# A change to a kernel

A Trainium2 kernel in raw Bass. Each change is traced through the code before it is run; then its result is given, and at the end why.

## The inputs

From the reference program:

~~~python
kernel_name = 'mk_hybrid_d1_jaxref_r8_6e7c26'
~~~

The reference program's inputs, by name, type and shape:

~~~text
L0_attn_a_x: float32 [32, 256, 128]
L0_attn_a_Wq: float32 [128, 128]
L0_attn_a_bq: float32 [128]
L0_attn_a_Wk: float32 [128, 128]
L0_attn_a_bk: float32 [128]
L0_attn_a_Wv: float32 [128, 128]
L0_attn_a_bv: float32 [128]
L0_attn_a_Wo: float32 [128, 128]
L0_attn_a_bo: float32 [128]
L0_attn_b_w_q: float32 [128, 128]
L0_attn_b_s_q: float32 []
L0_attn_b_b_q: float32 [128]
L0_attn_b_w_k: float32 [128, 128]
L0_attn_b_s_k: float32 []
L0_attn_b_b_k: float32 [128]
L0_attn_b_w_v: float32 [128, 128]
L0_attn_b_s_v: float32 []
L0_attn_b_b_v: float32 [128]
L0_attn_b_w_o: float32 [128, 128]
L0_attn_b_s_o: float32 []
L0_attn_b_b_o: float32 [128]
L0_ffn_W: float32 [128, 128]
L0_ffn_b: float32 [128]
L0_ffn_lora_down: float32 [4, 100]
L0_ffn_lora_up: float32 [50, 4]
L0_ffn_down_aux: float32 [100, 128]
L0_ffn_up_aux: float32 [128, 50]
~~~

## The kernel

This version passes the check below.

~~~python
import concourse.bass as bass
from concourse import mybir
from contextlib import ExitStack
TURNS, HALF = 64, 32
T, C, H, D = 256, 128, 16, 8
TT = T // 128
TERMS = [(0, 0), (0, 1), (0, 2), (1, 0), (1, 1), (2, 0)]
TERM_RUNS = [(0, 3), (1, 2), (2, 1)]
KMAX = 72
KALL = 74
SLOTS = H // 2
LN_EPS = 1e-5
FIRST, LAST = -5, TURNS + 3
UNROLL = 4
SEGMENTS = [(FIRST, 12, False), (7, 20, True), (27, 12, False), (39, 20, True), (59, 9, False)]
assert SEGMENTS[-1][0] + SEGMENTS[-1][1] - 1 == LAST
ST_BANK = [0, 1, 2] * 5 + [1]
ST_BEFORE = [max(j for j in range(-H, h) if ST_BANK[j % H] == ST_BANK[h]) for h in range(H)]
class Step:
    def __init__(self, c, i=None):
        self.c, self.i = c, i
    def has(self, off):
        return 0 <= self.c + off < TURNS
    def second(self, off):
        return self.c + off >= HALF
    def ring(self, off, size):
        return (self.c + off) % size
    def lin(self, per, off, extra=0):
        base = per * (self.c + off) + extra
        return base if self.i is None else self.i * (UNROLL * per) + base
def reach(eng, sem, n, per, off, extra=0):
    if per * (n.c + off) + extra > 0:
        eng.wait_ge(sem, n.lin(per, off, extra))
def reach_all(eng, n, *targets):
    values = [(sem, n.lin(per, off, extra)) for sem, per, off, extra in targets if per * (n.c + off) + extra > 0]
    if n.i is not None:
        values = [(sem, eng.to_reg(value)) for sem, value in values]
    for sem, value in values:
        eng.wait_ge(sem, value)
def steps(eng, body):
    for first, count, looped in SEGMENTS:
        if looped:
            with eng.Fori(0, count // UNROLL) as i:
                for u in range(UNROLL):
                    body(Step(first + u, i))
        else:
            for c in range(first, first + count):
                body(Step(c))
PACKS = {
    "pack_first": [("ident", 128, 128), ("wqT0", 128, 128), ("wkT0", 128, 128), ("cols0", 128, 3), ("cols1", 128, 3),
                   ("lo_downT", 100, 4), ("aux_down", 100, 128), ("lo_upT", 4, 50), ("aux_upT", 50, 128),
                   ("wfT", 128, 128)],
    "pack_second": [("cos_t", 128, 512), ("sin_t", 128, 512), ("wqT1", 128, 128), ("wkT1", 128, 128)]
                   + [(f"{w}{a}{r}", 128, 128) for a in range(2)
                      for w, r in (("wvT", ""), ("woT", ""), ("woP", 0), ("woP", 1))],
    "pack_rows": [("bo0", 128, 128), ("bo1", 128, 128), ("bf", 128, 128), ("scal", 128, 4)],
}
def build(nc, io, out):
    F32, BF16 = mybir.dt.float32, mybir.dt.bfloat16
    ALU, ACT, AX = mybir.AluOpType, mybir.ActivationFunctionType, mybir.AxisListType.X
    ctx = ExitStack()
    with ctx:
        def sb(name, shape, dt=F32):
            return ctx.enter_context(nc.sbuf_tensor(name, shape, dt))
        def sem(name):
            return ctx.enter_context(nc.semaphore(name))
        mid = nc.dram_tensor("mid", [HALF, T, C], F32, kind="Internal").ap()
        parts_dram = nc.dram_tensor("parts_dram", [2, 3, 2, 128, T], BF16, kind="Internal").ap()
        rsum_dram = nc.dram_tensor("rsum_dram", [128, 32], F32, kind="Internal").ap()
        packed = {}
        for name, fields in PACKS.items():
            tile = sb(name, [128, sum(width for _, _, width in fields)])
            at = 0
            for field, rows, width in fields:
                packed[field] = tile[0:rows, at:at + width]
                at += width
            packed[name] = tile[:, :]
        ident, wfT = packed["ident"], packed["wfT"]
        cos_t, sin_t = (packed[f].rearrange("p (w t) -> p w t", w=2) for f in ("cos_t", "sin_t"))
        wqT, wkT, wvT, woT, cols, bo_rows = ([packed[f"{f}{a}"] for a in range(2)]
                                             for f in ("wqT", "wkT", "wvT", "woT", "cols", "bo"))
        woP = [[packed[f"woP{a}{r}"] for r in range(2)] for a in range(2)]
        bf_rows, scal = packed["bf"], packed["scal"]
        lo_downT, aux_down, lo_upT, aux_upT = (packed[f] for f in ("lo_downT", "aux_down", "lo_upT", "aux_upT"))
        bv_rep = sb("bv_rep", [128, 2, 128])
        lo1 = sb("lo1", [4, 128])
        lo2 = sb("lo2", [50, 128])
        half_neg = sb("half_neg", [128, TT])
        xa = sb("xa", [128, 2, 2, TT, C])
        xr = sb("xr", [128, 2, 2, TT, C])
        x2 = sb("x2", [128, 2, 2, TT, C])
        xn = sb("xn", [128, TT, C])
        xnT = sb("xnT", [128, 4, T])
        qk_raw = sb("qk_raw", [128, 2, T])
        qk_swap = sb("qk_swap", [128, 2, T])
        qk_cos = sb("qk_cos", [128, 2, T])
        qk = sb("qk", [128, 2, 2, T])
        rest = sb("rest", [128, 2, T])
        part = sb("part", [128, 3, 2, T], BF16)
        qs = sb("qs", [KALL + 22, 4, H, T], BF16)
        ks = sb("ks", [KALL + 22, 4, H, T], BF16)
        mx = sb("mx", [128, 2, TT, H])
        mrow = sb("mrow", [H, 2, 2, T], BF16)
        vpad = sb("vpad", [128, 2, TT, 2, 8, 32])
        pt = sb("pt", [128, 4, 4, TT, T])
        o_sb = sb("o_sb", [128, 2, 2, T])
        rs = sb("rs", [128, 32])
        rinv = sb("rinv", [128, 32])
        rb = sb("rb", [128, 2, T])
        ctxn = sb("ctxn", [128, 2, T])
        xb = sb("xb", [128, TT, C])
        x1 = sb("x1", [128, TT, C])
        x1b = sb("x1b", [128, TT, C])
        x1n = sb("x1n", [128, TT, C])
        x1nT = sb("x1nT", [128, T])
        st1 = sb("st1", [128, TT, 6])
        mv1 = sb("mv1", [128, TT, 2])
        ve1 = sb("ve1", [128, TT])
        rstd1 = sb("rstd1", [128, TT])
        st2 = sb("st2", [128, TT, 6])
        mv2 = sb("mv2", [128, TT, 2])
        ve2 = sb("ve2", [128, TT])
        rstd2 = sb("rstd2", [128, TT])
        ps_st = ctx.enter_context(nc.psum_tensor("ps_st", [128, 3, TT, T], F32))
        ps_mx = ctx.enter_context(nc.psum_tensor("ps_mx", [128, 2, TT, T], F32))
        ps_pv = ctx.enter_context(nc.psum_tensor("ps_pv", [128, 2, T], F32))
        ps_small = ctx.enter_context(nc.psum_tensor("ps_small", [128, 2, 512], F32))
        consts_in, fill_in = sem("consts_in"), sem("fill_in")
        setup_pe, setup_dve, setup_pool = sem("setup_pe"), sem("setup_dve"), sem("setup_pool")
        xa_in = sem("xa_in")
        xr_in = sem("xr_in")
        x2_out = sem("x2_out")
        parts_out = sem("parts_out")
        stacks_in = sem("stacks_in")
        mrows_in = sem("mrows_in")
        rsum_in = sem("rsum_in")
        rinv_out = sem("rinv_out")
        rb_in = sem("rb_in")
        aggr1, aggr2 = sem("aggr1"), sem("aggr2")
        stats1, ve1_ok, rstd1_ok, xn_ok = sem("stats1"), sem("ve1_ok"), sem("rstd1_ok"), sem("xn_ok")
        xnT_ps, xnT_ok = sem("xnT_ps"), sem("xnT_ok")
        qk_ps, qk_ok, rope_a, rope_ok = sem("qk_ps"), sem("qk_ok"), sem("rope_a"), sem("rope_ok")
        part1_ok, part2_ok, rest_ok, parts_ok = sem("part1_ok"), sem("part2_ok"), sem("rest_ok"), sem("parts_ok")
        v_ps, v_ok = sem("v_ps"), sem("v_ok")
        mx_ps = sem("mx_ps")
        mx_ok = sem("mx_ok")
        mrow_ps, mrow1_ok, mrow2_ok = sem("mrow_ps"), sem("mrow1_ok"), sem("mrow2_ok")
        st_ps = sem("st_ps")
        exp_ok = sem("exp_ok")
        pv_ps = sem("pv_ps")
        o_ok, rinv_ok, norm_ok = sem("o_ok"), sem("rinv_ok"), sem("norm_ok")
        y_ps, xb_ok, x1_ok, x1b_ok = sem("y_ps"), sem("xb_ok"), sem("x1_ok"), sem("x1b_ok")
        stats2, ve2_ok, rstd2_ok, x1n_ok = sem("stats2"), sem("ve2_ok"), sem("rstd2_ok"), sem("x1n_ok")
        x1nT_ps, x1nT_ok = sem("x1nT_ps"), sem("x1nT_ok")
        z_ps, x2_ok = sem("z_ps"), sem("x2_ok")
        SMALL = {"xnT": (4, xnT_ok), "mrow": (1, mrow2_ok), "qk": (4, qk_ok), "x1nT": (-3, x1nT_ok),
                 "y": (-2, x1_ok), "v": (1, v_ok), "z": (-3, x2_ok)}
        ORDER = list(SMALL)
        def small(n, name, later=0):
            return ps_small[:, (n.c - later + ORDER.index(name)) % 2]
        def small_bank_free(eng, n, name):
            for at in range(ORDER.index(name) - 2, -3 * len(ORDER), -2):
                off, reader = SMALL[ORDER[at % len(ORDER)]]
                off += at // len(ORDER)
                if n.has(off):
                    return reach(eng, reader, n, 1, off + 1)
        block = ctx.enter_context(nc.Block())
        N_CONST = 16 * len(PACKS)
        N_FIXED = 10
        def pair_of(tensor, n, off):
            view = tensor.rearrange("(g two) (i p) c -> p g two i c", two=2, p=128)
            base = (n.c + off) // 2 % (HALF // 2)
            if n.i is None:
                return view[:, base]
            return view[:, bass.ds(n.i * (UNROLL // 2) + base, 1)].rearrange("p g two i c -> p (g two) i c")
        @block.sync
        def _(sp):
            sp.dma_start(xa[:, 0], pair_of(io["x"], Step(FIRST), -FIRST)).then_inc(xa_in, 16)
            sp.dma_start(packed["pack_first"], io["pack_first"]).then_inc(consts_in, 16)
            sp.dma_start(packed["pack_rows"], io["pack_rows"].partition_broadcast(128)).then_inc(consts_in, 16)
            rows = KALL - 48
            for stack, value in ((qs, 0), (ks, 1)):
                sp.dma_start(stack[48:KALL], io["fill"][value].partition_broadcast(rows)
                             .unsqueeze(1).broadcast_to((rows, 4, H * T))).then_inc(fill_in, 16)
            sp.dma_start(packed["pack_second"], io["pack_second"]).then_inc(consts_in, 16)
            def load_x(n, off, to, done):
                sp.dma_start(to[:, (n.c + off) // 2 % 2], pair_of(mid if n.second(off) else io["x"], n, off)
                             ).then_inc(done, 16)
            def step(n):
                load_xa, load_xr = n.c % 2 and n.has(5) and n.c > FIRST, n.c % 2 and n.has(-1)
                store = n.c % 2 and n.has(-4)
                waits = []
                if n.has(1):
                    waits += [(mrows_in, 32, 1, 0), (mrow1_ok, 1, 2, 0), (mrow2_ok, 1, 2, 0)]
                if load_xa:
                    waits += [(xa_in, 8, 5, 0), (xn_ok, 1, 3, 0)]
                    if n.second(5):
                        waits += [(x2_out, 8, 7 - HALF, 0)]
                if load_xr:
                    waits += [(xr_in, 8, -1, 0), (xb_ok, 1, -3, 0)]
                reach_all(sp, n, *waits)
                if n.has(1):
                    for i in range(2):
                        sp.dma_start(qs[KMAX + i:KMAX + i + 1, n.ring(1, 4)], mrow[:, n.ring(1, 2), i]
                                     ).then_inc(mrows_in, 16)
                if load_xa:
                    load_x(n, 5, xa, xa_in)
                if load_xr:
                    load_x(n, -1, xr, xr_in)
                waits = []
                if n.has(-1):
                    waits += [(rsum_in, 32, -1, 0), (o_ok, 1, 0, 0), (rinv_ok, 1, -1, 0)]
                if store:
                    waits += [(x2_out, 8, -5, 0), (x2_ok, 1, -3, 0)]
                reach_all(sp, n, *waits)
                if n.has(-1):
                    for i in range(2):
                        sp.dma_start(rs[64 * i:64 * i + 64, :], o_sb[16 + i:128:32, n.ring(-1, 2)]
                                     ).then_inc(rsum_in, 16)
                if store:
                    sp.dma_start(pair_of(out if n.second(-4) else mid, n, -5), x2[:, (n.c - 5) // 2 % 2]
                                 ).then_inc(x2_out, 16)
                if n.has(3):
                    reach_all(sp, n, (parts_ok, 1, 4, 0), (stacks_in, 96, 3, 0))
                    sp.dma_start(parts_dram[n.ring(3, 2)].rearrange("s w p t -> p (s w) t"),
                                 part[:, :, :, :].rearrange("p s w t -> p (s w) t")).then_inc(parts_out, 16)
                    reach_all(sp, n,
                              (parts_out, 16, 4, 0),
                              (st_ps, 16, 0, 0))
                    src = parts_dram[n.ring(3, 2)].rearrange("s w (d h) t -> s w d (h t)", d=D)
                    row = 0
                    for a, many in TERM_RUNS:
                        q_src = src[a:a + 1, 0].broadcast_to((many, D, H * T))
                        sp.dma_start(qs[row:row + many * D, n.ring(3, 4)], q_src).then_inc(stacks_in, 16)
                        sp.dma_start(ks[row:row + many * D, n.ring(3, 4)], src[0:many, 1]).then_inc(stacks_in, 16)
                        row += many * D
                if n.has(-1):
                    reach_all(sp, n, (rinv_ok, 1, 0, 0), (rb_in, 32, -1, 0))
                    sp.dma_start(rsum_dram, rinv[:, :]).then_inc(rinv_out, 16)
                    reach_all(sp, n, (rinv_out, 16, 0, 0), (norm_ok, 1, -1, 0))
                    back = rsum_dram.rearrange("(i j c) n -> i j (c n)", i=2, j=4)
                    for i in range(2):
                        sp.dma_start(rb[i:128:2], back[i].unsqueeze(1).broadcast_to((4, 16, 512))
                                     ).then_inc(rb_in, 16)
            steps(sp, step)
            sp.wait_ge(x2_out, 8 * TURNS)
        @block.gpsimd
        def _(pool):
            fixed = [(half_neg[:, :], -0.5), (vpad[:, :, :, :, :, :], 0.0)]
            fixed += [(vpad[:, ring, s, i, :, 16 + i:32:2], 1.0)
                      for i in range(2) for ring in range(2) for s in range(TT)]
            assert len(fixed) == N_FIXED
            for done, (place, value) in enumerate(fixed):
                nc.gpsimd.memset(place, value).then_inc(setup_pool, 1)
                pool.wait_ge(setup_pool, done + 1)
            pool.wait_ge(setup_dve, 5)
            def step(n):
                if n.has(-3):
                    reach(pool, ve2_ok, n, 1, -2)
                    nc.gpsimd.tensor_tensor(rstd2[:, :], ve2[:, :], half_neg[:, :], ALU.pow).then_inc(rstd2_ok, 1)
                if n.has(3):
                    now = qk[:, n.ring(3, 2)]
                    reach(pool, part1_ok, n, 1, 4)
                    nc.gpsimd.tensor_tensor(part[:, 1], now, part[:, 0], ALU.subtract)
                    nc.gpsimd.tensor_tensor(rest[:, :, :], now, part[:, 0], ALU.subtract).then_inc(rest_ok, 1)
                    reach(pool, rest_ok, n, 1, 4)
                    nc.gpsimd.tensor_tensor(part[:, 2], rest[:, :, :], part[:, 1], ALU.subtract).then_inc(parts_ok, 1)
                if n.has(-2):
                    reach(pool, rb_in, n, 32, -1)
                    reach(pool, y_ps, n, 1, -2)
                    nc.gpsimd.tensor_tensor(ctxn[:, :, :], o_sb[:, n.ring(-2, 2)], rb[:, :, :], ALU.mult
                                            ).then_inc(norm_ok, 1)
                    if n.c % 2 == 0:
                        reach(pool, xr_in, n, 8, 0)
                    reach(pool, x1_ok, n, 1, -2)
                    bias = bo_rows[int(n.second(-2))].unsqueeze(1).broadcast_to((128, TT, C))
                    nc.gpsimd.tensor_tensor(xb[:, :, :], xr[:, (n.c - 2) // 2 % 2, n.c % 2], bias, ALU.add
                                            ).then_inc(xb_ok, 1)
                if n.has(-3):
                    reach(pool, x2_ok, n, 1, -3)
                    nc.gpsimd.tensor_tensor(x1b[:, :, :], x1[:, :, :],
                                            bf_rows.unsqueeze(1).broadcast_to((128, TT, C)), ALU.add
                                            ).then_inc(x1b_ok, 1)
                if n.has(5):
                    reach(pool, ve1_ok, n, 1, 6)
                    nc.gpsimd.tensor_tensor(rstd1[:, :], ve1[:, :], half_neg[:, :], ALU.pow).then_inc(rstd1_ok, 1)
                if n.has(4) and not n.second(4):
                    reach(pool, qk_ok, n, 1, 5)
                    nc.gpsimd.tensor_tensor(qk_cos[:, :, :], qk_raw[:, :, :], cos_t, ALU.mult)
                    nc.gpsimd.tensor_tensor(qk_swap[:, :, :], qk_swap[:, :, :], sin_t, ALU.mult).then_inc(rope_a, 1)
                    reach(pool, rope_a, n, 1, 5)
                    nc.gpsimd.tensor_tensor(qk[:, n.ring(4, 2)], qk_cos[:, :, :], qk_swap[:, :, :], ALU.add
                                            ).then_inc(rope_ok, 1)
            steps(pool, step)
        @block.scalar
        def _(act):
            act.wait_ge(consts_in, N_CONST)
            act.wait_ge(setup_pool, N_FIXED)
            act.wait_ge(setup_dve, 5)
            def qk_out(n, w, half):
                src = small(n, "qk")[:, w * T:(w + 1) * T]
                if n.second(4):
                    return nc.scalar.activation(qk[:, n.ring(4, 2), w], src, ACT.Identity, scale=scal[:, w:w + 1],
                                                bias=cols[1][:, w:w + 1])
                if half == 0:
                    return nc.scalar.activation(qk_raw[:, w], src, ACT.Identity, bias=cols[0][:, w:w + 1])
                to, of = (slice(0, 64), slice(64, 128)) if half == 1 else (slice(64, 128), slice(0, 64))
                return nc.scalar.activation(qk_swap[to, w], src[of], ACT.Identity, bias=cols[0][of, w:w + 1])
            def step(n):
                for h in range(H):
                    if n.has(0):
                        u = h // 4
                        act.wait_ge(st_ps, n.lin(16, 0, h + 1))
                        if h % 4 == 0:
                            reach(act, pv_ps, n, 4, -1, u + 1)
                        nc.scalar.activation(pt[:, u, h % 4], ps_st[:, ST_BANK[h]], ACT.Exp,
                                             scale=float(D) ** -0.5).then_inc(exp_ok, 1)
                    if h == 1 and n.has(4):
                        reach(act, xnT_ps, n, 1, 5)
                        reach(act, v_ps, n, 1, 1)
                        nc.scalar.activation(xnT[:, n.ring(4, 4)], small(n, "xnT")[:, 0:T], ACT.Copy
                                             ).then_inc(xnT_ok, 1)
                    if h == 3 and n.has(1):
                        reach(act, mrow_ps, n, 1, 2)
                        reach(act, mrows_in, n, 32, 0)
                        nc.scalar.activation(mrow[:, n.ring(1, 2), 0], small(n, "mrow")[0:H, 0:T], ACT.Copy
                                             ).then_inc(mrow1_ok, 1)
                    if h == 4 and n.has(-1):
                        reach(act, pv_ps, n, 4, 0)
                        reach(act, norm_ok, n, 1, -2)
                        nc.scalar.activation(o_sb[:, n.ring(-1, 2)], ps_pv[:, :, :], ACT.Copy).then_inc(o_ok, 1)
                    if n.has(4) and n.second(4) and h == 5:
                        reach(act, qk_ps, n, 1, 5)
                        reach(act, parts_ok, n, 1, 3)
                        qk_out(n, 0, 0)
                        qk_out(n, 1, 0).then_inc(qk_ok, 1)
                    if n.has(4) and not n.second(4) and h in (5, 6, 8):
                        if h == 5:
                            reach(act, qk_ps, n, 1, 5)
                            reach(act, rope_ok, n, 1, 4)
                        lot = (5, 6, 8).index(h)
                        qk_out(n, 0, lot)
                        last = qk_out(n, 1, lot)
                        if lot == 2:
                            last.then_inc(qk_ok, 1)
                    if h == 7 and n.has(-3):
                        reach(act, x1nT_ps, n, 1, -2)
                        reach(act, z_ps, n, 1, -3)
                        nc.scalar.activation(x1nT[:, :], small(n, "x1nT")[:, 0:T], ACT.Copy).then_inc(x1nT_ok, 1)
                    if h == 13 and n.has(1):
                        reach(act, v_ps, n, 1, 2)
                        reach(act, pv_ps, n, 4, 0)
                        scale = scal[:, 2:3] if n.second(1) else 1.0
                        src = small(n, "v")[:, 0:TT * C].rearrange("p (s i h d) -> p s i h d", s=TT, i=2, h=8)
                        for i in range(2):
                            last = nc.scalar.activation(vpad[:, n.ring(1, 2), :, i, :, i:16:2], src[:, :, i],
                                                        ACT.Identity, scale=scale)
                        last.then_inc(v_ok, 1)
            steps(act, step)
        @block.vector
        def _(dve):
            dve.wait_ge(consts_in, N_CONST)
            dve.wait_ge(setup_pe, 1)
            nc.vector.tensor_copy(lo1[:, :], ps_small[0:4, 0, 0:128]).then_inc(setup_dve, 1)
            for a in range(2):
                nc.vector.tensor_copy(bv_rep[:, a], cols[a][:, 2:3].broadcast_to((128, 128)))
            dve.wait_ge(setup_pe, 2)
            nc.vector.tensor_copy(lo2[:, :], ps_small[0:50, 0, 0:128]).then_inc(setup_dve, 1)
            dve.wait_ge(setup_pe, 3)
            nc.vector.tensor_tensor(wfT, ps_small[:, 0, 0:128], wfT, ALU.add).then_inc(setup_dve, 1)
            dve.wait_ge(setup_pe, 4)
            nc.vector.tensor_tensor(bo_rows[0], ps_small[:, 0, 0:128], bo_rows[0], ALU.add).then_inc(setup_dve, 1)
            nc.vector.scalar_tensor_tensor(bo_rows[1], ps_small[:, 0, 128:256], scal[:, 3:4], bo_rows[1],
                                           ALU.mult, ALU.add).then_inc(setup_dve, 1)
            def statistics(x, stat, done):
                for i in range(TT):
                    last = nc.vector.bn_stats(stat[:, i, :], x[:, i, :])
                last.then_inc(done, 1)
            def variance(stat, mv, ve, n, off, stats_sem, aggr_sem, ve_sem):
                for i in range(TT):
                    last = nc.vector.bn_aggr(mv[:, i, :], stat[:, i, :])
                last.then_inc(aggr_sem, 1)
                reach(dve, aggr_sem, n, 1, off, 1)
                nc.vector.tensor_scalar(ve[:, :], mv[:, :, 1], LN_EPS, None, ALU.add).then_inc(ve_sem, 1)
            def tiles(bank):
                return bank[:, 0:TT * C].rearrange("p (i c) -> p i c", i=TT)
            def step(n):
                xa_now = xa[:, (n.c + 5) // 2 % 2, (n.c + 5) % 2]
                for h in range(H):
                    if h == 9 and n.has(5):
                        reach(dve, stats1, n, 1, 6)
                    if h == 15 and n.has(-2):
                        reach(dve, stats2, n, 1, -1)
                    if n.has(2):
                        if h == 0:
                            reach(dve, mrow_ps, n, 1, 1)
                        dve.wait_ge(mx_ps, n.lin(16, 2, h + 1))
                        nc.vector.tensor_reduce(mx[:, n.ring(2, 2), :, h], ps_mx[:, h % 2], AX, ALU.max,
                                                negate=True).then_inc(mx_ok, 1)
                    if h == 0 and n.has(-4):
                        reach(dve, x1b_ok, n, 1, -3)
                        reach(dve, z_ps, n, 1, -3)
                        if n.c % 2 == 0:
                            reach(dve, x2_out, n, 8, -6)
                        nc.vector.tensor_tensor(x2[:, (n.c - 4) // 2 % 2, n.c % 2], tiles(small(n, "z", 1)),
                                                x1b[:, :, :], ALU.add).then_inc(x2_ok, 1)
                    if h == 0 and n.has(3):
                        if n.second(3):
                            reach(dve, qk_ok, n, 1, 4)
                        else:
                            reach(dve, rope_ok, n, 1, 4)
                        reach(dve, parts_out, n, 16, 3)
                        nc.vector.tensor_copy(part[:, 0], qk[:, n.ring(3, 2)]).then_inc(part1_ok, 1)
                    if h == 2 and n.has(-3):
                        reach(dve, rstd2_ok, n, 1, -2)
                        reach(dve, x1nT_ps, n, 1, -3)
                        for i in range(TT):
                            last = nc.vector.tensor_scalar(x1n[:, i], x1[:, i], mv2[:, i, 0:1], rstd2[:, i:i + 1],
                                                           ALU.subtract, ALU.mult)
                        last.then_inc(x1n_ok, 1)
                    if h == 4 and n.has(1):
                        reach(dve, mrow1_ok, n, 1, 2)
                        nc.vector.tensor_tensor(mrow[:, n.ring(1, 2), 1], small(n, "mrow")[0:H, 0:T],
                                                mrow[:, n.ring(1, 2), 0], ALU.subtract).then_inc(mrow2_ok, 1)
                    if h == 7 and n.has(5):
                        if n.c % 2:
                            reach(dve, xa_in, n, 8, 7)
                        statistics(xa_now, st1, stats1)
                    if h == 9 and n.has(5):
                        variance(st1, mv1, ve1, n, 5, stats1, aggr1, ve1_ok)
                    if h == 10 and n.has(-1):
                        reach(dve, rsum_in, n, 32, 0)
                        reach(dve, rinv_out, n, 16, -1)
                        nc.vector.reciprocal(rinv[:, :], rs[:, :]).then_inc(rinv_ok, 1)
                    if h == 12 and n.has(-2):
                        reach(dve, y_ps, n, 1, -1)
                        reach(dve, xb_ok, n, 1, -1)
                        reach(dve, x1b_ok, n, 1, -2)
                        y = tiles(small(n, "y"))
                        if n.second(-2):
                            nc.vector.scalar_tensor_tensor(x1[:, :, :], y, scal[:, 3:4], xb[:, :, :],
                                                           ALU.mult, ALU.add).then_inc(x1_ok, 1)
                        else:
                            nc.vector.tensor_tensor(x1[:, :, :], y, xb[:, :, :], ALU.add).then_inc(x1_ok, 1)
                    if h == 13 and n.has(-2):
                        reach(dve, x1_ok, n, 1, -1)
                        statistics(x1, st2, stats2)
                    if h == 14 and n.has(5):
                        reach(dve, rstd1_ok, n, 1, 6)
                        reach(dve, xnT_ps, n, 1, 5)
                        for i in range(TT):
                            last = nc.vector.tensor_scalar(xn[:, i], xa_now[:, i], mv1[:, i, 0:1], rstd1[:, i:i + 1],
                                                           ALU.subtract, ALU.mult)
                        last.then_inc(xn_ok, 1)
                    if h == 15 and n.has(-2):
                        variance(st2, mv2, ve2, n, -2, stats2, aggr2, ve2_ok)
            steps(dve, step)
        @block.tensor
        def _(pe):
            mm = nc.tensor.matmul
            pe.wait_ge(consts_in, N_CONST)
            mm(ps_small[0:4, 0, 0:128], lo_downT, aux_down, start=True, stop=True).then_inc(setup_pe, 1)
            pe.wait_ge(setup_dve, 1)
            mm(ps_small[0:50, 0, 0:128], lo_upT, lo1[:, :], start=True, stop=True).then_inc(setup_pe, 1)
            pe.wait_ge(setup_dve, 2)
            mm(ps_small[:, 0, 0:128], lo2[:, :], aux_upT, start=True, stop=True).then_inc(setup_pe, 1)
            pe.wait_ge(setup_dve, 3)
            for a in range(2):
                last = mm(ps_small[:, 0, a * 128:a * 128 + 128], bv_rep[:, a], woT[a], start=True, stop=True)
            last.then_inc(setup_pe, 1)
            pe.wait_ge(setup_dve, 5)
            pe.wait_ge(fill_in, 32)
            pe.wait_ge(setup_pool, N_FIXED)
            def key_major_scores(n, h):
                if h == 0:
                    reach(pe, mrows_in, n, 32, 1)
                reach(pe, exp_ok, n, 16, 0, ST_BEFORE[h] + 1)
                r = n.ring(0, 4)
                for s in range(TT):
                    last = mm(ps_st[:, ST_BANK[h], s], ks[0:KALL, r, h, s * 128:s * 128 + 128],
                              qs[0:KALL, r, h, :], start=True, stop=True)
                last.then_inc(st_ps, 1)
            def token_major_scores(n, h):
                if h == 0:
                    reach(pe, stacks_in, n, 96, 3)
                r = n.ring(2, 4)
                reach(pe, mx_ok, n, 16, 2, h - 1)
                for i in range(TT):
                    last = mm(ps_mx[:, h % 2, i], qs[0:KMAX, r, h, i * 128:i * 128 + 128],
                              ks[0:KMAX, r, h, :], start=True, stop=True)
                last.then_inc(mx_ps, 1)
            def times_v(n, off, u, s):
                i, r = u % 2, u // 2
                if s == 0:
                    reach(pe, exp_ok, n, 16, off, 4 * u + 4)
                    if u == 0:
                        reach(pe, v_ok, n, 1, off + 1)
                        reach(pe, o_ok, n, 1, off)
                for j in range(4):
                    last = mm(ps_pv[32 * j:32 * j + 32, r], vpad[:, n.ring(off, 2), s, i, r * 4 + j, :],
                              pt[:, u, j, s], start=(i == 0 and s == 0), stop=(i == 1 and s == 1))
                if s == 1:
                    last.then_inc(pv_ps, 1)
            def small_product(n, name):
                off, _ = SMALL[name]
                if not n.has(off):
                    return
                bank, a = small(n, name), int(n.second(off))
                small_bank_free(pe, n, name)
                if name == "xnT":
                    reach(pe, xn_ok, n, 1, 5)
                    for i in range(TT):
                        last = nc.tensor.transpose(bank[:, i * 128:i * 128 + 128], xn[:, i], ident)
                    last.then_inc(xnT_ps, 1)
                if name == "mrow":
                    reach(pe, mx_ok, n, 16, 2)
                    for i in range(TT):
                        last = nc.tensor.transpose(bank[0:H, i * 128:i * 128 + 128], mx[:, n.ring(1, 2), i, :], ident)
                    last.then_inc(mrow_ps, 1)
                if name == "qk":
                    reach(pe, xnT_ok, n, 1, 5)
                    for w, weight in enumerate((wqT, wkT)):
                        last = mm(bank[:, w * T:(w + 1) * T], weight[a], xnT[:, n.ring(4, 4)], start=True, stop=True)
                    last.then_inc(qk_ps, 1)
                if name == "x1nT":
                    reach(pe, x1n_ok, n, 1, -2)
                    for i in range(TT):
                        last = nc.tensor.transpose(bank[:, i * 128:i * 128 + 128], x1n[:, i], ident)
                    last.then_inc(x1nT_ps, 1)
                if name == "y":
                    reach(pe, norm_ok, n, 1, -1)
                    for i in range(TT):
                        for r in range(2):
                            last = mm(bank[:, i * C:i * C + C], ctxn[:, r, i * 128:i * 128 + 128], woP[a][r],
                                      start=(r == 0), stop=(r == 1))
                    last.then_inc(y_ps, 1)
                if name == "v":
                    for i in range(TT):
                        last = mm(bank[:, i * C:i * C + C], xnT[:, n.ring(1, 4), i * 128:i * 128 + 128], wvT[a],
                                  start=True, stop=True)
                    last.then_inc(v_ps, 1)
                if name == "z":
                    reach(pe, x1nT_ok, n, 1, -2)
                    for i in range(TT):
                        last = mm(bank[:, i * C:i * C + C], x1nT[:, i * 128:i * 128 + 128], wfT,
                                  start=True, stop=True)
                    last.then_inc(z_ps, 1)
            AT_SLOT = {0: "xnT", 1: "mrow", 2: "qk", 3: "x1nT", 5: "y", 6: "v", 7: "z"}
            def step(n):
                for k in range(SLOTS):
                    for h in (2 * k, 2 * k + 1):
                        if n.has(0):
                            key_major_scores(n, h)
                        if h % 2 == 0 and k in AT_SLOT:
                            small_product(n, AT_SLOT[k])
                        if n.has(2):
                            token_major_scores(n, h)
                    if k >= 2 and n.has(0):
                        times_v(n, 0, (k - 2) // 2, k % 2)
                    if k < 2 and n.has(-1):
                        times_v(n, -1, 3, k)
            steps(pe, step)
def kernel(**inputs):
    import numpy as np
    import concourse.bacc as bacc
    from concourse.bass_utils import run_bass_kernel_spmd
    g = {k: np.asarray(v) for k, v in inputs.items()}
    a, b, f = "L0_attn_a_", "L0_attn_b_", "L0_ffn_"
    names = [(a + "Wq", a + "Wk", a + "Wv", a + "Wo", a + "bq", a + "bk", a + "bv", a + "bo"),
             (b + "w_q", b + "w_k", b + "w_v", b + "w_o", b + "b_q", b + "b_k", b + "b_v", b + "b_o")]
    qk_order = np.array([8 * h + d for d in range(8) for h in range(16)])
    head = lambda i, r, j: 4 * (2 * r + i) + j
    v_order = np.array([8 * head(i, r, j) + d for i in range(2) for r in range(2) for j in range(4) for d in range(8)])
    inv_freq = (1.0 / 10000.0 ** (np.arange(0, 8, 2, dtype=np.float32) / 8)).astype(np.float32)
    angle = np.arange(256, dtype=np.float32)[None, :] * inv_freq[:, None]
    cos_t = np.repeat(np.cos(angle), 16, axis=0)
    sin_t = np.repeat(np.sin(angle), 16, axis=0)
    cos_t = np.concatenate([cos_t, cos_t]).astype(np.float32)
    sin_t = np.concatenate([-sin_t, sin_t]).astype(np.float32)
    fields = {
        "ident": np.eye(128, dtype=np.float32),
        "cos_t": np.concatenate([cos_t, cos_t], axis=1), "sin_t": np.concatenate([sin_t, sin_t], axis=1),
        "wfT": g[f + "W"].T, "lo_downT": g[f + "lora_down"].T, "aux_down": g[f + "down_aux"],
        "lo_upT": g[f + "lora_up"].T, "aux_upT": g[f + "up_aux"].T, "bf": g[f + "b"],
        "scal": np.stack([g[b + "s_q"], g[b + "s_k"], g[b + "s_v"], g[b + "s_o"]]).reshape(4),
    }
    for n, (wq, wk, wv, wo, bq, bk, bv, bo) in enumerate(names):
        fields[f"wqT{n}"] = g[wq][qk_order].T
        fields[f"wkT{n}"] = g[wk][qk_order].T
        fields[f"wvT{n}"] = g[wv][v_order].T
        fields[f"woT{n}"] = g[wo].T
        fields[f"cols{n}"] = np.stack([g[bq][qk_order], g[bk][qk_order], g[bv]], axis=1)
        fields[f"bo{n}"] = g[bo]
        for r in range(2):
            padded = np.zeros((128, 128), np.float32)
            for i in range(2):
                for j in range(4):
                    padded[32 * j + i:32 * j + 16:2] = g[wo].T[8 * head(i, r, j):8 * head(i, r, j) + 8]
            fields[f"woP{n}{r}"] = padded
    arrays = {"x": g[a + "x"],
              "fill": np.stack([np.zeros(H * T), np.ones(H * T)]).astype(mybir.dt.np(mybir.dt.bfloat16))}
    for name, pack in PACKS.items():
        if name == "pack_rows":
            arrays[name] = np.concatenate([fields[field] for field, _, _ in pack])
            continue
        tile = np.zeros((128, sum(width for _, _, width in pack)), np.float32)
        at = 0
        for field, rows, width in pack:
            tile[0:rows, at:at + width] = fields[field]
            at += width
        arrays[name] = tile
    arrays = {f"in_{k}": np.ascontiguousarray(v) for k, v in arrays.items()}
    nc = bacc.Bacc("TRN2", target_bir_lowering=False, num_devices=1)
    io = {k[3:]: nc.dram_tensor(k, v.shape, mybir.dt.from_np(v.dtype), kind="ExternalInput").ap()
          for k, v in arrays.items()}
    out = nc.dram_tensor("out", (32, 256, 128), mybir.dt.float32, kind="ExternalOutput").ap()
    build(nc, io, out)
    r = run_bass_kernel_spmd(nc, [arrays], core_ids=[0])
    return r.results[0]["out"]
~~~

## The check

Each version is built for the chip and then run in the instruction-level simulator with its race detector on. The run must end, and the outputs must be finite and agree with the reference within bounds. A version can fail by a data race, a semaphore race, a deadlock, NaN or inf, wrong values, a read of memory that it has not written, or a refusal by the build. The simulator fills memory that was never written with NaN and refuses most reads of bytes that still belong to an earlier tile.

## Change 1, to the kernel above

~~~diff
--- before.py
+++ after.py
@@ -12,7 +12,7 @@
 LN_EPS = 1e-5
 FIRST, LAST = -5, TURNS + 3
 UNROLL = 4
-SEGMENTS = [(FIRST, 12, False), (7, 20, True), (27, 12, False), (39, 20, True), (59, 9, False)]
+SEGMENTS = [(FIRST, 11, False), (6, 20, True), (26, 11, False), (37, 20, True), (57, 11, False)]
 assert SEGMENTS[-1][0] + SEGMENTS[-1][1] - 1 == LAST
 ST_BANK = [0, 1, 2] * 5 + [1]
 ST_BEFORE = [max(j for j in range(-H, h) if ST_BANK[j % H] == ST_BANK[h]) for h in range(H)]
@@ -140,7 +140,7 @@
         stats1, ve1_ok, rstd1_ok, xn_ok = sem("stats1"), sem("ve1_ok"), sem("rstd1_ok"), sem("xn_ok")
         xnT_ps, xnT_ok = sem("xnT_ps"), sem("xnT_ok")
         qk_ps, qk_ok, rope_a, rope_ok = sem("qk_ps"), sem("qk_ok"), sem("rope_a"), sem("rope_ok")
-        part1_ok, part2_ok, rest_ok, parts_ok = sem("part1_ok"), sem("part2_ok"), sem("rest_ok"), sem("parts_ok")
+        rest_ok, parts_ok = sem("rest_ok"), sem("parts_ok")
         v_ps, v_ok = sem("v_ps"), sem("v_ok")
         mx_ps = sem("mx_ps")
         mx_ok = sem("mx_ok")
@@ -187,15 +187,19 @@
                 sp.dma_start(to[:, (n.c + off) // 2 % 2], pair_of(mid if n.second(off) else io["x"], n, off)
                              ).then_inc(done, 16)
             def step(n):
-                load_xa, load_xr = n.c % 2 and n.has(5) and n.c > FIRST, n.c % 2 and n.has(-1)
+                load_xa, load_xr = n.c % 2 == 0 and n.has(6), n.c % 2 and n.has(-1)
                 store = n.c % 2 and n.has(-4)
                 waits = []
+                if n.has(3):
+                    reach_all(sp, n, (parts_ok, 1, 4, 0), (stacks_in, 96, 3, 0))
+                    sp.dma_start(parts_dram[n.ring(3, 2)].rearrange("s w p t -> p (s w) t"),
+                                 part[:, :, :, :].rearrange("p s w t -> p (s w) t")).then_inc(parts_out, 16)
                 if n.has(1):
                     waits += [(mrows_in, 32, 1, 0), (mrow1_ok, 1, 2, 0), (mrow2_ok, 1, 2, 0)]
                 if load_xa:
-                    waits += [(xa_in, 8, 5, 0), (xn_ok, 1, 3, 0)]
-                    if n.second(5):
-                        waits += [(x2_out, 8, 7 - HALF, 0)]
+                    waits += [(xa_in, 8, 6, 0), (xn_ok, 1, 4, 0)]
+                    if n.second(6):
+                        waits += [(x2_out, 8, 8 - HALF, 0)]
                 if load_xr:
                     waits += [(xr_in, 8, -1, 0), (xb_ok, 1, -3, 0)]
                 reach_all(sp, n, *waits)
@@ -204,12 +208,12 @@
                         sp.dma_start(qs[KMAX + i:KMAX + i + 1, n.ring(1, 4)], mrow[:, n.ring(1, 2), i]
                                      ).then_inc(mrows_in, 16)
                 if load_xa:
-                    load_x(n, 5, xa, xa_in)
+                    load_x(n, 6, xa, xa_in)
                 if load_xr:
                     load_x(n, -1, xr, xr_in)
                 waits = []
                 if n.has(-1):
-                    waits += [(rsum_in, 32, -1, 0), (o_ok, 1, 0, 0), (rinv_ok, 1, -1, 0)]
+                    waits += [(rsum_in, 32, -1, 0), (o_ok, 2, 0, 0), (rinv_ok, 1, -1, 0)]
                 if store:
                     waits += [(x2_out, 8, -5, 0), (x2_ok, 1, -3, 0)]
                 reach_all(sp, n, *waits)
@@ -221,9 +225,6 @@
                     sp.dma_start(pair_of(out if n.second(-4) else mid, n, -5), x2[:, (n.c - 5) // 2 % 2]
                                  ).then_inc(x2_out, 16)
                 if n.has(3):
-                    reach_all(sp, n, (parts_ok, 1, 4, 0), (stacks_in, 96, 3, 0))
-                    sp.dma_start(parts_dram[n.ring(3, 2)].rearrange("s w p t -> p (s w) t"),
-                                 part[:, :, :, :].rearrange("p s w t -> p (s w) t")).then_inc(parts_out, 16)
                     reach_all(sp, n,
                               (parts_out, 16, 4, 0),
                               (st_ps, 16, 0, 0))
@@ -260,7 +261,10 @@
                     nc.gpsimd.tensor_tensor(rstd2[:, :], ve2[:, :], half_neg[:, :], ALU.pow).then_inc(rstd2_ok, 1)
                 if n.has(3):
                     now = qk[:, n.ring(3, 2)]
-                    reach(pool, part1_ok, n, 1, 4)
+                    if n.second(3):
+                        reach(pool, qk_ok, n, 1, 4)
+                    else:
+                        reach(pool, rope_ok, n, 1, 4)
                     nc.gpsimd.tensor_tensor(part[:, 1], now, part[:, 0], ALU.subtract)
                     nc.gpsimd.tensor_tensor(rest[:, :, :], now, part[:, 0], ALU.subtract).then_inc(rest_ok, 1)
                     reach(pool, rest_ok, n, 1, 4)
@@ -289,7 +293,9 @@
                     nc.gpsimd.tensor_tensor(qk_cos[:, :, :], qk_raw[:, :, :], cos_t, ALU.mult)
                     nc.gpsimd.tensor_tensor(qk_swap[:, :, :], qk_swap[:, :, :], sin_t, ALU.mult).then_inc(rope_a, 1)
                     reach(pool, rope_a, n, 1, 5)
-                    nc.gpsimd.tensor_tensor(qk[:, n.ring(4, 2)], qk_cos[:, :, :], qk_swap[:, :, :], ALU.add
+                    nc.gpsimd.tensor_tensor(qk[:, n.ring(4, 2)], qk_cos[:, :, :], qk_swap[:, :, :], ALU.add)
+                    reach(pool, parts_out, n, 16, 4)
+                    nc.gpsimd.tensor_tensor(part[:, 0], qk_cos[:, :, :], qk_swap[:, :, :], ALU.add
                                             ).then_inc(rope_ok, 1)
             steps(pool, step)
         @block.scalar
@@ -297,14 +303,15 @@
             act.wait_ge(consts_in, N_CONST)
             act.wait_ge(setup_pool, N_FIXED)
             act.wait_ge(setup_dve, 5)
-            def qk_out(n, w, half):
+            def qk_out(n, w, lot):
                 src = small(n, "qk")[:, w * T:(w + 1) * T]
                 if n.second(4):
-                    return nc.scalar.activation(qk[:, n.ring(4, 2), w], src, ACT.Identity, scale=scal[:, w:w + 1],
+                    to = part[:, 0, w] if lot == 1 else qk[:, n.ring(4, 2), w]
+                    return nc.scalar.activation(to, src, ACT.Identity, scale=scal[:, w:w + 1],
                                                 bias=cols[1][:, w:w + 1])
-                if half == 0:
+                if lot == 0:
                     return nc.scalar.activation(qk_raw[:, w], src, ACT.Identity, bias=cols[0][:, w:w + 1])
-                to, of = (slice(0, 64), slice(64, 128)) if half == 1 else (slice(64, 128), slice(0, 64))
+                to, of = (slice(0, 64), slice(64, 128)) if lot == 1 else (slice(64, 128), slice(0, 64))
                 return nc.scalar.activation(qk_swap[to, w], src[of], ACT.Identity, bias=cols[0][of, w:w + 1])
             def step(n):
                 for h in range(H):
@@ -325,23 +332,26 @@
                         reach(act, mrows_in, n, 32, 0)
                         nc.scalar.activation(mrow[:, n.ring(1, 2), 0], small(n, "mrow")[0:H, 0:T], ACT.Copy
                                              ).then_inc(mrow1_ok, 1)
+                    if h == 12 and n.has(0):
+                        reach(act, pv_ps, n, 4, 0, 2)
+                        reach(act, norm_ok, n, 1, -1)
+                        nc.scalar.activation(o_sb[:, n.ring(0, 2), 0], ps_pv[:, 0], ACT.Copy).then_inc(o_ok, 1)
                     if h == 4 and n.has(-1):
                         reach(act, pv_ps, n, 4, 0)
-                        reach(act, norm_ok, n, 1, -2)
-                        nc.scalar.activation(o_sb[:, n.ring(-1, 2)], ps_pv[:, :, :], ACT.Copy).then_inc(o_ok, 1)
-                    if n.has(4) and n.second(4) and h == 5:
-                        reach(act, qk_ps, n, 1, 5)
-                        reach(act, parts_ok, n, 1, 3)
-                        qk_out(n, 0, 0)
-                        qk_out(n, 1, 0).then_inc(qk_ok, 1)
-                    if n.has(4) and not n.second(4) and h in (5, 6, 8):
+                        nc.scalar.activation(o_sb[:, n.ring(-1, 2), 1], ps_pv[:, 1], ACT.Copy).then_inc(o_ok, 1)
+                    if n.has(4) and h in (5, 6, 8)[:2 if n.second(4) else 3]:
                         if h == 5:
                             reach(act, qk_ps, n, 1, 5)
-                            reach(act, rope_ok, n, 1, 4)
+                            if n.second(4):
+                                reach(act, parts_ok, n, 1, 3)
+                            else:
+                                reach(act, rope_ok, n, 1, 4)
+                        if n.second(4) and h == 6:
+                            reach(act, parts_out, n, 16, 4)
                         lot = (5, 6, 8).index(h)
                         qk_out(n, 0, lot)
                         last = qk_out(n, 1, lot)
-                        if lot == 2:
+                        if lot == (1 if n.second(4) else 2):
                             last.then_inc(qk_ok, 1)
                     if h == 7 and n.has(-3):
                         reach(act, x1nT_ps, n, 1, -2)
@@ -372,10 +382,10 @@
             nc.vector.tensor_tensor(bo_rows[0], ps_small[:, 0, 0:128], bo_rows[0], ALU.add).then_inc(setup_dve, 1)
             nc.vector.scalar_tensor_tensor(bo_rows[1], ps_small[:, 0, 128:256], scal[:, 3:4], bo_rows[1],
                                            ALU.mult, ALU.add).then_inc(setup_dve, 1)
-            def statistics(x, stat, done):
-                for i in range(TT):
-                    last = nc.vector.bn_stats(stat[:, i, :], x[:, i, :])
-                last.then_inc(done, 1)
+            def statistics(x, stat, done, tile):
+                last = nc.vector.bn_stats(stat[:, tile, :], x[:, tile, :])
+                if tile == TT - 1:
+                    last.then_inc(done, 1)
             def variance(stat, mv, ve, n, off, stats_sem, aggr_sem, ve_sem):
                 for i in range(TT):
                     last = nc.vector.bn_aggr(mv[:, i, :], stat[:, i, :])
@@ -387,7 +397,7 @@
             def step(n):
                 xa_now = xa[:, (n.c + 5) // 2 % 2, (n.c + 5) % 2]
                 for h in range(H):
-                    if h == 9 and n.has(5):
+                    if h == 6 and n.has(5):
                         reach(dve, stats1, n, 1, 6)
                     if h == 15 and n.has(-2):
                         reach(dve, stats2, n, 1, -1)
@@ -397,38 +407,33 @@
                         dve.wait_ge(mx_ps, n.lin(16, 2, h + 1))
                         nc.vector.tensor_reduce(mx[:, n.ring(2, 2), :, h], ps_mx[:, h % 2], AX, ALU.max,
                                                 negate=True).then_inc(mx_ok, 1)
-                    if h == 0 and n.has(-4):
-                        reach(dve, x1b_ok, n, 1, -3)
-                        reach(dve, z_ps, n, 1, -3)
-                        if n.c % 2 == 0:
-                            reach(dve, x2_out, n, 8, -6)
-                        nc.vector.tensor_tensor(x2[:, (n.c - 4) // 2 % 2, n.c % 2], tiles(small(n, "z", 1)),
-                                                x1b[:, :, :], ALU.add).then_inc(x2_ok, 1)
-                    if h == 0 and n.has(3):
-                        if n.second(3):
-                            reach(dve, qk_ok, n, 1, 4)
-                        else:
-                            reach(dve, rope_ok, n, 1, 4)
-                        reach(dve, parts_out, n, 16, 3)
-                        nc.vector.tensor_copy(part[:, 0], qk[:, n.ring(3, 2)]).then_inc(part1_ok, 1)
-                    if h == 2 and n.has(-3):
-                        reach(dve, rstd2_ok, n, 1, -2)
-                        reach(dve, x1nT_ps, n, 1, -3)
-                        for i in range(TT):
-                            last = nc.vector.tensor_scalar(x1n[:, i], x1[:, i], mv2[:, i, 0:1], rstd2[:, i:i + 1],
-                                                           ALU.subtract, ALU.mult)
-                        last.then_inc(x1n_ok, 1)
                     if h == 4 and n.has(1):
                         reach(dve, mrow1_ok, n, 1, 2)
                         nc.vector.tensor_tensor(mrow[:, n.ring(1, 2), 1], small(n, "mrow")[0:H, 0:T],
                                                 mrow[:, n.ring(1, 2), 0], ALU.subtract).then_inc(mrow2_ok, 1)
-                    if h == 7 and n.has(5):
-                        if n.c % 2:
+                    if h in (2, 3) and n.has(-3):
+                        if h == 2:
+                            reach(dve, rstd2_ok, n, 1, -2)
+                            reach(dve, x1nT_ps, n, 1, -3)
+                        last = nc.vector.tensor_scalar(x1n[:, h - 2], x1[:, h - 2], mv2[:, h - 2, 0:1],
+                                                       rstd2[:, h - 2:h - 1], ALU.subtract, ALU.mult)
+                        if h == 3:
+                            last.then_inc(x1n_ok, 1)
+                    if h in (1, 5) and n.has(5):
+                        if h == 1 and n.c % 2:
                             reach(dve, xa_in, n, 8, 7)
-                        statistics(xa_now, st1, stats1)
-                    if h == 9 and n.has(5):
+                        statistics(xa_now, st1, stats1, h // 4)
+                    if h == 6 and n.has(5):
                         variance(st1, mv1, ve1, n, 5, stats1, aggr1, ve1_ok)
-                    if h == 10 and n.has(-1):
+                    if h in (10, 11) and n.has(5):
+                        if h == 10:
+                            reach(dve, rstd1_ok, n, 1, 6)
+                            reach(dve, xnT_ps, n, 1, 5)
+                        last = nc.vector.tensor_scalar(xn[:, h - 10], xa_now[:, h - 10], mv1[:, h - 10, 0:1],
+                                                       rstd1[:, h - 10:h - 9], ALU.subtract, ALU.mult)
+                        if h == 11:
+                            last.then_inc(xn_ok, 1)
+                    if h == 9 and n.has(-1):
                         reach(dve, rsum_in, n, 32, 0)
                         reach(dve, rinv_out, n, 16, -1)
                         nc.vector.reciprocal(rinv[:, :], rs[:, :]).then_inc(rinv_ok, 1)
@@ -442,18 +447,19 @@
                                                            ALU.mult, ALU.add).then_inc(x1_ok, 1)
                         else:
                             nc.vector.tensor_tensor(x1[:, :, :], y, xb[:, :, :], ALU.add).then_inc(x1_ok, 1)
-                    if h == 13 and n.has(-2):
-                        reach(dve, x1_ok, n, 1, -1)
-                        statistics(x1, st2, stats2)
-                    if h == 14 and n.has(5):
-                        reach(dve, rstd1_ok, n, 1, 6)
-                        reach(dve, xnT_ps, n, 1, 5)
-                        for i in range(TT):
-                            last = nc.vector.tensor_scalar(xn[:, i], xa_now[:, i], mv1[:, i, 0:1], rstd1[:, i:i + 1],
-                                                           ALU.subtract, ALU.mult)
-                        last.then_inc(xn_ok, 1)
+                    if h in (13, 14) and n.has(-2):
+                        if h == 13:
+                            reach(dve, x1_ok, n, 1, -1)
+                        statistics(x1, st2, stats2, h - 13)
                     if h == 15 and n.has(-2):
                         variance(st2, mv2, ve2, n, -2, stats2, aggr2, ve2_ok)
+                    if h == 15 and n.has(-3):
+                        reach(dve, x1b_ok, n, 1, -2)
+                        reach(dve, z_ps, n, 1, -2)
+                        if n.c % 2:
+                            reach(dve, x2_out, n, 8, -5)
+                        nc.vector.tensor_tensor(x2[:, (n.c - 3) // 2 % 2, (n.c - 3) % 2], tiles(small(n, "z")),
+                                                x1b[:, :, :], ALU.add).then_inc(x2_ok, 1)
             steps(dve, step)
         @block.tensor
         def _(pe):
@@ -495,7 +501,8 @@
                     reach(pe, exp_ok, n, 16, off, 4 * u + 4)
                     if u == 0:
                         reach(pe, v_ok, n, 1, off + 1)
-                        reach(pe, o_ok, n, 1, off)
+                    if u % 2 == 0:
+                        reach(pe, o_ok, n, 2, off, r - 1)
                 for j in range(4):
                     last = mm(ps_pv[32 * j:32 * j + 32, r], vpad[:, n.ring(off, 2), s, i, r * 4 + j, :],
                               pt[:, u, j, s], start=(i == 0 and s == 0), stop=(i == 1 and s == 1))
~~~

### Trace

1. Hunks in order.
- `SEGMENTS`: loops now cover steps 6–25 and 37–56.
- `part1_ok` and `part2_ok` are removed.
- SP: `load_xa` moves to even steps with offset 6. The `part` to `parts_dram` DMA moves to the head of the step. The `o_ok` wait counts 2 per turn.
- Pool: the `part1_ok` wait becomes `qk_ok` or `rope_ok`. Pool now writes `part[:, 0]` after a `parts_out` wait.
- ACT: `qk_out` lot 1 writes `part[:, 0, w]` in the second half. The `o_sb` copy splits into `ps_pv[:, 0]` at h == 12 and `ps_pv[:, 1]` at h == 4.
- DVE: `statistics` works per tile. The `xn`, `x1n`, `x2` and reciprocal slots move. The `part[:, 0]` copy is removed with its waits on `qk_ok`/`rope_ok` and `parts_out`.
- PE: the `o_ok` wait is per half `r`.

2. Segments. −5+11 = 6, 6+20 = 26, 26+11 = 37, 37+20 = 57, and 57+11−1 = 67 = `LAST`. Inside the loops the offsets of `has`, `second` and `pair_of` run from −5 to 6.
- Loop 1: 25+6 = 31 < 32, and `has(-5)` holds at step 6.
- Loop 2: 37−5 = 32, so `second` holds throughout, and 56+6 = 62 < 64.
- `pair_of` with offset 6 at step 24 gives pair 15. With offset −5 at step 37 it gives 32//2 % 16 = 0.
- The flags stay constant inside both loops.

3. `xa`. Step −4 loads turns 2 and 3 into slot 1 after `xa_in` ≥ 16. Step −2 loads turns 4 and 5 into slot 0 after `xn_ok` ≥ 2, so turns 0 and 1 are normalised. DVE at step −3 waits for `xa_in` ≥ 8·4 = 32, which the step −4 load supplies. At step 26 the `mid` read waits for `x2_out` ≥ 8·(26+8−32) = 16, the store of turns 0 and 1. These counts agree.

4. `part`. Pool at step c−1 writes `part[:, 0]` for turn c+3 after `parts_out` ≥ 16·(c+3), which is the dump of turn c+2. At step c it waits for `rope_ok` ≥ c+4 before reading.
- Step 28 (turn 32) has ACT waiting for `parts_out` ≥ 16·32 at h == 6. `qk_ok` rises after lot 1, and Pool at step 29 waits for `qk_ok` ≥ 33.
- Pool's writes to `part[:, 1]` and `part[:, 2]` follow that `parts_out` wait through `rope_ok` or `qk_ok`.
- The dump at the head of SP step c needs `parts_ok` ≥ c+4 from Pool step c, which depends on step c−1 work only. No cycle forms here.

5. `x2`. DVE step 3 writes turn 0 into `x2[:, 0, 0]`. Step 7 writes turn 4 after `x2_out` ≥ 16. The store at step 5 waits for `x2_ok` ≥ 2 (turns 0 and 1). `small(n, "z")` at step c has index (c+6) % 2, equal to the former `small(n, "z", 1)` at step c+1. Pool's `x1b` write waits for `x2_ok` ≥ c−3, which step c−1 raises. This place closes.

6. `o_ok` counts. Turn t gives increment 2t+1 at step t, h == 12, and increment 2t+2 at step t+1, h == 4. PE for turn t waits for 2t−1 at u = 0 (half 0 of turn t−1 read) and for 2t at u = 2 (half 1 of turn t−1 read). SP at step c waits for 2c, both halves of turn c−1. The `o_sb` overwrite at h == 12 waits for `norm_ok` ≥ c−1, so turn c−2 in the same ring slot is consumed. The data hazards on bytes are covered.

7. Bank geometry of `ps_pv`. The shape is `[128, 2, T]` in F32 with T = 256, so 2·256·4 = 2048 bytes per partition. `ps_st` takes 3 banks, `ps_mx` 2, `ps_pv` 1 and `ps_small` 2, which makes 8. Halves `ps_pv[:, 0]` and `ps_pv[:, 1]` therefore lie in one bank. The Trainium skill, page "PSUM — Partial Sum Buffer", states that two engines on the same bank and quadrant at once collide even at disjoint columns, and that the guard must go by bank and quadrant, not by address.

8. Is ACT's new read of half 0 ordered against PE's writes of half 1? Take step 0.
- `times_v(n, 0, (k - 2) // 2, k % 2)` gives u = 1 at k = 4 and 5, and u = 2 at k = 6 and 7.
- `pv_ps` reaches 2 after k = 5.
- ACT at h == 12 waits for `st_ps` ≥ 13 and runs the exp. It then passes `reach(act, pv_ps, n, 4, 0, 2)`, skips the `norm_ok` wait (value −1), and reads `ps_pv[:, 0]` on all 128 partitions.
- PE at k = 6 issues the scores for h = 12 and 13 and then `times_v` with u = 2, s = 0, r = 1.
- Its waits are `exp_ok` ≥ 4·2+4 = 12, the exp of h = 11, and `reach(pe, o_ok, n, 2, off, r - 1)` with value 0, which is skipped.
- The matmuls write `ps_pv[32 * j:32 * j + 32, 1]` for j = 0 to 3, all four quadrants.

9. Does another wait give the order? The copy's increment is `o_ok` = 1, and PE first waits for `o_ok` ≥ 1 at step 1, k = 2. The h = 13 scores wait for `exp_ok` ≥ `ST_BEFORE[13]` + 1 = 11, which comes before the copy. The "v" and token-major waits at k = 6 name `x1nT_ok` or earlier readers and `mx_ok`, none of which follows the copy. In the other direction, ACT waits only for `pv_ps` ≥ 2, while u = 2 raises it to 3. The u = 2, s = 0 matmuls and the copy have no order either way. For a middle turn such as 20, the copy is increment 41 and PE at u = 2 asks for only 40. For turn 63 the figures are 127 and 126. The same gap exists in every turn.

10. The second copy has the same shape. ACT at step c, h == 4, reads half 1 of turn c−1 as increment 2c. PE at k = 2 writes half 0 of turn c after `o_ok` ≥ 2c−1 and `exp_ok` ≥ 16c+4, the exp of h = 3. Neither follows that copy. The earlier wait covered the single copy of the whole bank, and that order is now lost.

11. Accumulation bits. `start` at u = 2 clears the bits of the bank after group r = 0 has finished at u = 1. `start` at u = 0 of the next turn follows u = 3 at k = 0 and 1. The values stay right.

12. Remaining places.
- `st1` tile 0 at h == 1 and tile 1 at h == 5 precede the `stats1` wait at h == 6.
- `xn` at h == 10 needs `rstd1_ok` from Pool step c. Before it, Pool waits for `x2_ok`, `x1_ok` and `rb_in` values raised in step c−1, and for `ve1_ok` from h == 6.
- The reciprocal at h == 9 needs `rsum_in` ≥ 32c from SP, which needs `o_ok` ≥ 2c at ACT h == 4.
- ACT h == 6 needs the dump at the head of SP's step, which waits on nothing later. No deadlock was found.

13. Weighing. Byte-level hazards, counts and loop bounds close. The fault is the unordered ACT read and PE write in the single `ps_pv` bank, steps 8 to 10, present on every schedule and first met at step 0. The bytes are disjoint, so a pass requires a detector that ignores banks. The forecast is a PSUM bank conflict reported as a data race.

Verdict before the run: it fails with a data race (chance of passing: 10 in 100).

### Result

The version failed with a data race.

~~~text
PsumBankConflict: PSUM bank conflict (core 0): PE WRITE(ps_pv) and the earlier Activation READ(ps_pv) both use PSUM bank 5, partitions 0-31, and nothing orders them: the earlier instruction is Activation instruction #53 and engine PE is only synchronized with Activation instructions through #51.
Prior Instruction I-2209 : ACT Activation wait:S[pv_ps]>=2 out=[dt.float32@o_sb_set:[[1024, 128], [1, 256]]] in=[dt.float32@ps_pv_set:[[512, 128], [1, 256]], 0, 1, 0] func=ActivationFunctionType.Copy  update:S[o_ok]++1
Current Instruction I-7366 :  PE Matmult wait:S[exp_ok]>=12 out=[dt.float32@ps_pv_set+256:[[512, 32], [1, 256]]] in=[dt.float32@pt_set+4096:[[8192, 128], [1, 256]], dt.float32@vpad_set+128:[[2048, 128], [1, 32]]] start_tensor_calc=True stop_tensor_calc=False tile_size=(128, 32) tile_position=(0, 0) 
~~~

## Trying a fix

Steps 8 to 10 already found it. Bank 5 is `ps_pv`; Activation #53 is the `pv_ps` ≥ 2 copy of half 0, and the Matmult writing at +256 waits only for `exp_ok` ≥ 12, which covers Activation #51. Both `o_ok` waits must count the latest copy.

~~~diff
--- before.py
+++ after.py
@@ -503,5 +503,5 @@
                         reach(pe, v_ok, n, 1, off + 1)
                     if u % 2 == 0:
-                        reach(pe, o_ok, n, 2, off, r - 1)
+                        reach(pe, o_ok, n, 2, off, r)
                 for j in range(4):
                     last = mm(ps_pv[32 * j:32 * j + 32, r], vpad[:, n.ring(off, 2), s, i, r * 4 + j, :],
~~~

For turn c, u = 0 now waits for 2c and u = 2 for 2c+1, so each bank switch follows the preceding copy, including step 10's pair. The `pv_ps` waits order the other direction. The new risk is a cycle at h == 12, but its copy needs only scores issued before u = 2, `pv_ps` from u = 1, and `norm_ok` already required by "y" at k = 5. A second fault hidden behind the early stop remains possible. Chance of passing: 88 in 100.

The patched version passed the check.

The pass confirms that `o_ok` ≥ 2c at u = 0 and ≥ 2c+1 at u = 2 leave no conflict or deadlock that the check finds; the patched version was not run on a chip. The patch cures the fault and keeps the split copy. It gives up the overlap of each copy with the next half's matmuls. The forecast's "each bank switch" is a switch of halves within one bank. No other place needs mending.

## Why change 1 failed

The rule that decides the case comes from the Trainium skill, page "PSUM — Partial Sum Buffer": accesses of two engines must be ordered per bank and quadrant, even at disjoint columns.

Before the change, one copy of `ps_pv[:, :, :]` waited for all four products of its turn, and `reach(pe, o_ok, n, 1, off)` at u == 0 held the next turn's first write until that copy was complete.

A chip would be harmed whenever the two overlap in time: the page reports error 1004 and wrong read data (not run).

The trace in hindsight. Steps 7 to 9 decided it, and they hold: the shared bank, the unordered pair and the search for another wait that could order it. The message settles the doubt of step 13, since the detector tracks banks and quadrants. The second conflict, step 10, holds by reading but was not reached in the failing run; the patched version orders that pair too, with the same edited wait.

To carry over. When the evacuation of a PSUM tensor is split into parts, compute which parts share a 2 KiB bank and quadrant. Then check that each engine's accesses to that bank and quadrant are ordered against every other engine's accesses to it, not only against those to the same columns.
